# A change to a kernel

A Trainium2 kernel in raw Bass. Each change is traced through the code before it is run; then its result is given, and at the end why.

## The inputs

The reference program's inputs, by name, type and shape:

~~~text
L0_attn_x: float32 [8, 512, 128]
L0_attn_ln_g: float32 [128]
L0_attn_ln_b: float32 [128]
L0_attn_Wq: float32 [128, 128]
L0_attn_bq: float32 [128]
L0_attn_Wk: float32 [128, 128]
L0_attn_bk: float32 [128]
L0_attn_Wv: float32 [128, 128]
L0_attn_bv: float32 [128]
L0_attn_Wp: float32 [128, 128]
L0_attn_Wo: float32 [128, 128]
L0_attn_bo: float32 [128]
L0_attn_u_bias: float32 [16, 8]
L0_attn_v_bias: float32 [16, 8]
L0_ffn_rW: float32 [128, 8]
L0_ffn_rb: float32 [8]
L0_ffn_W1: float32 [8, 128, 512]
L0_ffn_b1: float32 [8, 512]
L0_ffn_W2: float32 [8, 512, 128]
L0_ffn_b2: float32 [8, 128]
L0_ffn_sW1: float32 [2, 128, 512]
L0_ffn_sb1: float32 [2, 512]
L0_ffn_sW2: float32 [2, 512, 128]
L0_ffn_sb2: float32 [2, 128]
L0_c: float32 [8, 128]
L0_wmod: float32 [128, 768]
L1_attn_Wq: float32 [128, 128]
L1_attn_Wk: float32 [128, 128]
L1_attn_Wv: float32 [128, 128]
L1_attn_Wo: float32 [128, 128]
L1_attn_lq1: float32 [8]
L1_attn_lk1: float32 [8]
L1_attn_lq2: float32 [8]
L1_attn_lk2: float32 [8]
L1_ffn_router_w: float32 [8, 128]
L1_ffn_router_b: float32 [8]
L1_ffn_w1: float32 [8, 128, 512]
L1_ffn_b1: float32 [8, 512]
L1_ffn_w2: float32 [8, 512, 128]
L1_ffn_b2: float32 [8, 128]
L1_ffn_gamma: float32 [128]
L1_ffn_beta: float32 [128]
L1_c: float32 [8, 128]
L1_wmod: float32 [128, 768]
~~~

## The kernel

This version passes the check below. Parts that the changes do not touch are left out, as marked.

~~~python
import math
from contextlib import ExitStack
import concourse.bass as bass
from concourse import mybir
F32 = mybir.dt.float32
BF16 = mybir.dt.bfloat16
ALU = mybir.AluOpType
ACT = mybir.ActivationFunctionType
AX_X = mybir.AxisListType.X
P = 128
B = 8
S = 512
D = 128
NB = S // P
HG = 4
GH = 4
DH = 8
NG = B * HG
PARTS = 6
KC = PARTS * DH
KM = 64
Q_PARTS = (0, 0, 1, 1, 0, 2)
K_PARTS = (0, 1, 0, 1, 2, 0)
HID = 512
HC = HID // P
NE = 8
NSH = 2
AW = S + 2
SCALE = DH ** -0.5
BIG = -1.0e30
SQUARE_SUM_LIMIT = 3.402e38
# ... lines 32 to 36 left out
def build(nc, a, out):
    with ExitStack() as ctx:
        def sb(name, shape, dt=F32, scope=ctx):
            return scope.enter_context(nc.sbuf_tensor(name, shape, dt))
# ... lines 41 to 44 left out
        qs_d = dram("qs_d", [NG, KC, GH * S], BF16)
        qv_d = dram("qv_d", [NG, KC, GH * S], BF16)
        ks_d = dram("ks_d", [NG, KC, GH * S], BF16)
        ws_d = dram("ws_d", [HG, KC, GH * 2 * P], BF16)
        vx_d = dram("vx_d", [NG, P, NB * GH * 32])
# ... lines 50 to 52 left out
        o_d = dram("o_d", [NG, 32, GH, S])
        nm_d = dram("nm_d", [NG, GH, S], BF16)
        qs1_d = dram("qs1_d", [NG, KC, GH * S], BF16)
        ks1_d = dram("ks1_d", [NG, KC, GH * S], BF16)
        vx1_d = dram("vx1_d", [NG, P, NB * GH * 32])
        x1t_d = dram("x1t_d", [B, P, S])
        o1_d = dram("o1_d", [NG, GH, 32, S])
        mod_d = dram("mod_d", [2, B, P, 6])
        ident = sb("ident", [P, P])
        identb = sb("identb", [P, P], BF16)
        masks = sb("masks", [P, 4 * P + 2], BF16)
# ... lines 64 to 69 stand in the diff
        tie_low = sb("tie_low", [P, NE * NE])
        ones_row = sb("ones_row", [1, P])
        rot_cos = sb("rot_cos", [P, S])
        rot_sin = sb("rot_sin", [P, S])
        pe_hi = sb("pe_hi", [P, 2 * S], BF16)
        pe_lo = sb("pe_lo", [P, 2 * S], BF16)
        vec = sb("vec", [P, len(VEC)])
# ... lines 77 to 101 left out
        bank = [ctx.enter_context(nc.psum_tensor(n, [P, S], F32))
                for n in ("exp0", "exp1", "expdiag0", "expdiag1", "max0", "max1", "maxdiag", "outsum")]
        exp_bank, expdiag_bank, max_bank = bank[0:2], bank[2:4], bank[4:6]
        maxdiag_bank, out_bank = bank[6], bank[7]
        phase_done = sem("phase_done")
        def barrier(eng, k):
            eng.drain().then_inc(phase_done, 1)
            eng.wait_ge(phase_done, 5 * (k + 1))
        block = ctx.enter_context(nc.Block())
        load_const = sem("load_const")
        load_ffn = sem("load_ffn")
        setup_dve = sem("setup_dve")
# ... lines 114 to 120 stand in the diff
        S_PE = ["mods", "lam"]
        setup_scope = ExitStack()
        wp_rest = sb("wp_rest", [P, 2 * P], F32, setup_scope)
        wp_part = [sb(f"wp_part{i}", [P, 2 * P], BF16, setup_scope) for i in range(3)]
        wpt = sb("wpt", [P, 2 * P], F32, setup_scope)
        wmod = sb("wmod", [P, 2, 6 * P], F32, setup_scope)
        ct = sb("ct", [P, 2, B], F32, setup_scope)
        pe_f = sb("pe_f", [P, 2 * S], F32, setup_scope)
        masks_f = sb("masks_f", [P, 4 * P + 2], F32, setup_scope)
        setup_scope.close()
        const_loads = [(ident[:, :], a["c_ident"]), (masks_f[:, :], a["c_masks"]),
# ... lines 132 to 140 left out
        def setup_sp(sp):
            for dst, src in const_loads:
                sp.dma_start(dst, src).then_inc(load_const, 16)
            for dst, src in ffn_loads:
                sp.dma_start(dst, src).then_inc(load_ffn, 16)
            sp.wait_ge(setup_dve, sat(S_DVE, "gate"))
            for layer in range(2):
                sp.dma_start(mod_d[layer].rearrange("b p m -> p b m"), mod_sb[:, layer]).then_inc(setup_store, 16)
            sp.wait_ge(setup_dve, sat(S_DVE, "wp3"))
# ... lines 150 to 154 left out
        def setup_v(v):
            vec_e = nc.vector
            vec_e.memset(eps_col[:, :], EPS).then_inc(setup_dve, 1)
            vec_e.memset(ones_col[:, :], 1.0).then_inc(setup_dve, 1)
            v.wait_ge(load_const, 16 * len(const_loads))
            vec_e.tensor_tensor(qu_bias[:, :], col["bq"], col["u"], ALU.add).then_inc(setup_dve, 1)
            vec_e.tensor_tensor(qv_bias[:, :], col["bq"], col["v"], ALU.add).then_inc(setup_dve, 1)
# ... lines 162 to 167 stand in the diff
            v.wait_ge(setup_act, sat(S_ACT, "silu_exp"))
            vec_e.tensor_scalar(silu_b[:, :], silu_a[:, :], 1.0, None, ALU.add).then_inc(setup_dve, 1)
            v.wait_ge(setup_dve, sat(S_DVE, "silu_1p"))
            vec_e.reciprocal(silu_a[:, :], silu_b[:, :]).then_inc(setup_dve, 1)
            v.wait_ge(setup_dve, sat(S_DVE, "silu_r"))
            vec_e.tensor_tensor(silu_b[:, :], silu_a[:, :], ct[:, :, :].rearrange("p l b -> p (l b)"),
                                ALU.mult).then_inc(setup_dve, 1)
            v.wait_ge(setup_pe, sat(S_PE, "mods"))
            vec_e.tensor_copy(mod_sb[:, :, :, :],
                              bank[0][:, 0:2 * 6 * B].rearrange("p (l m b) -> p l b m", l=2, m=6)
                              ).then_inc(setup_dve, 1)
            v.wait_ge(setup_dve, sat(S_DVE, "mods"))
            for m in (CA, CB):
                vec_e.tensor_scalar(mod_sb[:, :, :, m], mod_sb[:, :, :, m], 1.0, None, ALU.add).then_inc(setup_dve, 1)
# ... lines 182 to 184 left out
            vec_e.tensor_scalar(g_t, gates, 0.0, 2.0, ALU.is_ge, ALU.mult).then_inc(setup_dve, 1)
            vec_e.scalar_tensor_tensor(out=g_s, in0=gates, scalar=-1.0, in1=gates, op0=ALU.mult,
                                       op1=ALU.max).then_inc(setup_dve, 1)
            v.wait_ge(setup_dve, sat(S_DVE, "abs"))
            vec_e.tensor_scalar(g_s, g_s, 0.25, None, ALU.max).then_inc(setup_dve, 1)
            v.wait_ge(setup_dve, sat(S_DVE, "mag"))
            vec_e.scalar_tensor_tensor(out=gates, in0=g_t, scalar=-1.0, in1=g_s, op0=ALU.add,
                                       op1=ALU.mult).then_inc(setup_dve, 1)
            for i in range(2):
                vec_e.tensor_tensor(lam_t[:, 8 + i * DH:8 + (i + 1) * DH], lam_in[:, 2 * i * DH:(2 * i + 1) * DH],
                                    lam_in[:, (2 * i + 1) * DH:(2 * i + 2) * DH], ALU.mult).then_inc(setup_dve, 1)
            for i in range(2):
                v.wait_ge(setup_dve, sat(S_DVE, f"lam_p{i + 1}"))
                vec_e.tensor_reduce(lam_t[:, i:i + 1], lam_t[:, 8 + i * DH:8 + (i + 1) * DH], AX_X,
                                    ALU.add).then_inc(setup_dve, 1)
            v.wait_ge(setup_act, sat(S_ACT, "lam_e2"))
            vec_e.tensor_tensor(lam_t[:, 4:5], lam_t[:, 3:4], lam_t[:, 2:3], ALU.subtract).then_inc(setup_dve, 1)
            v.wait_ge(setup_dve, sat(S_DVE, "lam_d"))
            vec_e.tensor_scalar(lam_t[:, 5:6], lam_t[:, 4:5], -LAMBDA_INIT, None, ALU.add).then_inc(setup_dve, 1)
            def lam(i, n=1):
                return lam_t[:, i:i + n]
            v.wait_ge(setup_dve, sat(S_DVE, "lam_o"))
            vec_e.scalar_tensor_tensor(out=lam(6), in0=lam(5), scalar=-1.0, in1=lam(5), op0=ALU.mult,
                                       op1=ALU.max).then_inc(setup_dve, 1)
            v.wait_ge(setup_dve, sat(S_DVE, "lam_abs"))
            vec_e.tensor_scalar(lam(6), lam(6), 1.0, None, ALU.max).then_inc(setup_dve, 1)
            v.wait_ge(setup_dve, sat(S_DVE, "lam_max"))
            vec_e.reciprocal(lam_out[:, 0:1], lam(6)).then_inc(setup_dve, 1)
            v.wait_ge(setup_dve, sat(S_DVE, "lam_s"))
            vec_e.tensor_tensor(lam(7), lam_out[:, 0:1], lam_out[:, 0:1], ALU.mult).then_inc(setup_dve, 1)
            vec_e.tensor_tensor(lam_out[:, 1:2], lam_out[:, 0:1], lam(5), ALU.mult).then_inc(setup_dve, 1)
            v.wait_ge(setup_dve, sat(S_DVE, "lam_sq"))
            vec_e.tensor_scalar(lam_out[:, 2:3], lam(7), SQUARE_SUM_LIMIT / 16, None, ALU.mult).then_inc(setup_dve, 1)
            vec_e.tensor_scalar(lam_out[:, 3:4], lam(7), EPS, 1e-19, ALU.mult, ALU.max).then_inc(setup_dve, 1)
            v.wait_ge(setup_pe, sat(S_PE, "lam"))
            vec_e.tensor_copy(lam_cols[:, :], bank[1][:, 0:4]).then_inc(setup_dve, 1)
            src = wpt
            for i in range(3):
                vec_e.tensor_copy(wp_part[i][:, :], src[:, :]).then_inc(setup_dve, 1)
                if i < 2:
                    v.wait_ge(setup_dve, sat(S_DVE, f"wp{i + 1}"))
                    vec_e.tensor_tensor(wp_rest[:, :], src[:, :], wp_part[i][:, :], ALU.subtract).then_inc(setup_dve, 1)
                    v.wait_ge(setup_dve, sat(S_DVE, f"wr{i + 1}"))
                src = wp_rest
        def setup_g(g):
            for count in counts:
                g.sem_inc(count.sem, count.credit)
        def setup_a(act):
            act.wait_ge(load_const, 16 * len(const_loads))
            nc.scalar.activation(silu_a[:, :], ct[:, :, :].rearrange("p l b -> p (l b)"), ACT.Exp,
                                 scale=-1.0).then_inc(setup_act, 1)
            for i in range(2):
                act.wait_ge(setup_dve, sat(S_DVE, f"lam_s{i + 1}"))
                nc.scalar.activation(lam_t[:, 2 + i:3 + i], lam_t[:, i:i + 1], ACT.Exp).then_inc(setup_act, 1)
        def setup_t(pe):
            pe.wait_ge(load_const, 16 * len(const_loads))
            pe.wait_ge(setup_dve, sat(S_DVE, "silu"))
            for layer in range(2):
                for m in range(6):
                    c0 = (layer * 6 + m) * B
                    mm = nc.tensor.matmul(bank[0][:, c0:c0 + B], wmod[:, layer, m * P:(m + 1) * P],
                                          silu_b[:, layer * B:(layer + 1) * B], start=True, stop=True)
            mm.then_inc(setup_pe, 1)
            pe.wait_ge(setup_dve, sat(S_DVE, "lam_eps"))
            nc.tensor.matmul(bank[1][:, 0:4], ones_row[:, :], lam_out[:, :], start=True, stop=True).then_inc(setup_pe, 1)
        heads_scope = ExitStack()
        qs = [sb(f"qs{i}", [KM + 1, GH, S], BF16, heads_scope) for i in range(2)]
        ks = [sb(f"ks{i}", [KM + 1, GH, S], BF16, heads_scope) for i in range(2)]
        qvs = [sb(f"qvs{i}", [KC, GH, S], BF16, heads_scope) for i in range(2)]
        wps = [sb(f"wps{i}", [KC, GH, 2 * P], BF16, heads_scope) for i in range(2)]
# ... lines 255 to 276 left out
        def one(ap, b):
            return ap[b] if isinstance(b, int) else ap[bass.ds(b, 1)].squeeze(0)
        def groups(ap, b):
            return ap[HG * b:HG * (b + 1)] if isinstance(b, int) else ap[bass.ds(HG * b, HG)]
        def store_stack(sp, dst, b, parts, order, done):
            for slot in range(PARTS):
                sp.dma_start(groups(dst, b)[:, slot * DH:(slot + 1) * DH].rearrange("g d (h n) -> g (d h) n", h=GH),
# ... lines 284 to 286 left out
        class Count:
            def __init__(self, name):
                self.sem, self.credit = sem(name), CREDIT
                counts.append(self)
            def at(self, value):
                return value + self.credit
# ... lines 293 to 296 left out
            def at(self, step, b):
                return self.credit * (b + 1) + self.steps.index(step) + 1
        class Layernorm:
# ... lines 300 to 304 left out
            def mean(self, src, pe_steps):
                nc.tensor.matmul(self.stat[:, :], mean_w[:, :], src[:, :], start=True, stop=True).then_inc(pe_steps.sem, 1)
# ... lines 307 to 313 left out
            def log(self, act, tag, b, pe_steps, act_steps, eps=None):
                act.wait_ge(pe_steps.sem, pe_steps.at(f"{tag}_var", b))
                nc.scalar.activation(self.log_var[:, :], self.stat[:, :], ACT.Ln,
                                     bias=eps_col[:, :] if eps is None else eps).then_inc(act_steps.sem, 1)
            def exp(self, act, tag, b, act_steps):
                act.wait_ge(act_steps.sem, act_steps.at(f"{tag}_log", b))
                nc.scalar.activation(self.rstd[:, :], self.log_var[:, :], ACT.Exp, scale=-0.5).then_inc(act_steps.sem, 1)
# ... lines 321 to 323 left out
            def center(self, v, tag, b, src, pe_steps, dve_steps):
                v.wait_ge(pe_steps.sem, pe_steps.at(f"{tag}_mean", b))
                nc.vector.tensor_tensor(self.centered[:, :], src[:, :], self.stat[:, :], ALU.subtract).then_inc(dve_steps.sem, 1)
# ... lines 327 to 329 left out
            def affine(self, v, tag, b, dst, mul, add, dve_steps):
                v.wait_ge(dve_steps.sem, dve_steps.at(f"{tag}_norm", b))
                nc.vector.tensor_scalar(dst[:, :], self.normed[:, :], mul, add, ALU.mult, ALU.add).then_inc(dve_steps.sem, 1)
        ln0 = Layernorm("ln0_", bank[6])
        ln1 = Layernorm("ln1_", bank[7])
        def split_part(queue, eng, i, src, parts, remainder, steps, tag, b):
            if i:
                src = remainder
                queue.wait_ge(steps.sem, steps.at(f"{tag}_r{i}", b))
            eng.tensor_tensor(parts[i][:, :], src[:, :], ones_col[:, :].broadcast_to([P, S]), ALU.mult).then_inc(steps.sem, 1)
            if i < 2:
                queue.wait_ge(steps.sem, steps.at(f"{tag}_{i + 1}", b))
                eng.tensor_tensor(remainder[:, :], src[:, :], parts[i][:, :], ALU.subtract).then_inc(steps.sem, 1)
# ... lines 343 to 422 left out
        def proj_v(v):
# ... lines 424 to 434 left out
            def biases(b):
                v.wait_ge(p2_pe.sem, p2_pe.at("q", b))
                ve.tensor_scalar(qu[:, :], bank[0][:, :], qu_bias[:, :], None, ALU.add).then_inc(p2_dve.sem, 1)
                v.wait_ge(p2_pool.sem, p2_pool.at("qv_3", b - 1))
                ve.tensor_scalar(qv[:, :], bank[0][:, :], qv_bias[:, :], None, ALU.add).then_inc(p2_dve.sem, 1)
                v.wait_ge(p2_pe.sem, p2_pe.at("k", b))
                ve.tensor_scalar(kt[:, :], bank[1][:, :], col["bk"], None, ALU.add).then_inc(p2_dve.sem, 1)
# ... lines 442 to 485 left out
        def proj_pool(g):
            def split_weights(e, count):
                ones = ones_col[:, :].broadcast_to([P, HID])
# ... lines 489 to 491 left out
                for i, (hi_e, lo_e, whole_e) in enumerate((up_parts, down_parts)):
                    nc.gpsimd.tensor_tensor(hi_e, whole_e, ones, ALU.mult).then_inc(weight_parts.sem, 1)
# ... lines 494 to 542 left out
        def proj_t(pe):
            def turn(b):
                pe.wait_ge(x_loaded.sem, x_loaded.at(16 * (b + 1)))
                pe.wait_ge(p0_dve.sem, p0_dve.at("x_t", b - 1))
                for t in range(NB):
                    mm = nc.tensor.transpose(bank[4][:, t * P:(t + 1) * P], x_tok[:, t, :], ident[:, :])
# ... lines 549 to 560 left out
            def project_v(b):
                pe.wait_ge(p2_act.sem, p2_act.at("v_x", b - 1))
                nc.tensor.matmul(bank[2][:, :], w0[:, 2 * P:3 * P], xn[:, :], start=True, stop=True).then_inc(p2_pe.sem, 1)
                for t in range(NB):
                    nc.tensor.matmul(bank[3][:, t * P:(t + 1) * P], xn[:, t * P:(t + 1) * P], w0[:, 3 * P:4 * P],
                                     start=True, stop=False)
                    mm = nc.tensor.matmul(bank[3][:, t * P:(t + 1) * P], ones_row[:, :], rows[:, 0:P],
# ... lines 568 to 597 left out
        def layer0_heads():
# ... lines 599 to 692 left out
            def pe_max(pe, n, r, par, h, ib):
                item = n_rot + h * NB + ib
                dst = max_bank[item % 2]
# ... lines 696 to 698 left out
                i0 = ib * P
# ... lines 700 to 706 left out
                if ib < NB - 1:
                    nc.tensor.matmul(dst[:, i0 + P:S], a_hi[par][:, h, i0 + 1:i0 + P + 1], pe_hi[:, i0 + P:S],
                                     start=False, stop=False, skip_group_check=True)
                    nc.tensor.matmul(dst[:, i0 + P:i0 + P + 1], identb[:, :], corner, start=False, stop=False,
                                     skip_group_check=True)
                nc.tensor.matmul(dst[:, 0:i0 + P], a_hi[par][:, h, i0:i0 + P], pe_hi[:, S:S + i0 + P],
                                 start=False, stop=False, skip_group_check=True)
                nc.tensor.matmul(dst[:, i0:i0 + P], identb[:, :], mask_low, start=False, stop=True,
                                 skip_group_check=True).then_inc(max_ready.sem, 1)
# ... lines 716 to 718 left out
                mm = nc.tensor.matmul(dia, identb[:, :], mask_up, start=False, stop=True)
                if ib == NB - 1:
                    mm.then_inc(diag_ready.sem, 1)
            def pe_max_rows(pe, n):
                pe.wait_ge(max_padded.sem, max_padded.at(n + 1))
                pe.wait_ge(neg_max_ready.sem, neg_max_ready.at(n))
                for ib in range(NB):
                    mm = nc.tensor.matmul(maxdiag_bank[:, ib * P:(ib + 1) * P], max_pad[:, ib, :], identb[:, :],
                                          start=True, stop=True)
                mm.then_inc(max_turned.sem, 1)
            def pe_exp(pe, g, par, jb, h):
                u = jb * GH + h
                dst = exp_bank[u % 2]
                j0 = jb * P
# ... lines 733 to 736 left out
                def position(out_ap, table, cols, stop=False):
                    for pe_part, a_part in ((pe_hi, a_hi), (pe_hi, a_lo), (pe_lo, a_hi)):
                        mm = nc.tensor.matmul(out_ap, pe_part[:, table + j0:table + j0 + P], a_part[par][:, h, cols],
# ... lines 740 to 746 left out
                nc.tensor.matmul(dst[:, j0:j0 + P], identb[:, :], mask_t_low, start=False, stop=True,
                                 skip_group_check=True).then_inc(exp_ready.sem, 1)
# ... lines 749 to 753 left out
                mm = nc.tensor.matmul(dia, identb[:, :], mask_t_up, start=False, stop=True, skip_group_check=True)
                if h == GH - 1:
                    mm.then_inc(expdiag_ready.sem, 1)
            def pe_pv(pe, g, r, par, jb):
# ... lines 758 to 765 left out
                for h in range(GH):
                    mm = nc.tensor.matmul(out_bank[32 * h:32 * h + 32, jb * P:(jb + 1) * P], val[par][:, jb, h, :],
                                          prob_diag[jb % 2][:, h, :], start=False, stop=(jb == NB - 1),
                                          skip_group_check=True)
# ... lines 770 to 869 left out
            def act_group(act, g):
                for jb in range(NB):
                    for h in range(GH):
# ... lines 873 to 876 left out
                        nc.scalar.activation(prob[jb % 2][:, h, :], exp_bank[u % 2][:, :], ACT.Exp,
                                             scale=SCALE).then_inc(exp_used.sem, 1)
# ... lines 879 to 1003 left out
        def ffn_v(v):
# ... lines 1005 to 1033 left out
            def router(b):
# ... lines 1035 to 1051 left out
                ve.tensor_tensor(gt_v, gt_v, eq_v, ALU.add).then_inc(f1_dve.sem, 1)
                v.wait_ge(f1_dve.sem, f1_dve.at("cmp", b))
                ve.tensor_reduce(rank[:, :, :], cmp_gt[:, :, :, :], AX_X, ALU.add).then_inc(f1_dve.sem, 1)
# ... lines 1055 to 1060 left out
                ve.tensor_reduce(raw_sum[:, :], w_tok[:, :, :], AX_X, ALU.add).then_inc(f1_dve.sem, 1)
# ... lines 1062 to 1090 left out
            def shared(b):
# ... lines 1092 to 1094 left out
                ve.tensor_scalar(moe[:, :], bank[4][:, :], sh_bias[:, :], 1.0 / NSH, ALU.add, ALU.mult).then_inc(f2_dve.sem, 1)
# ... lines 1096 to 1102 left out
            def residual2(b):
                v.wait_ge(summed.sem, summed.at(NE * (b + 1)))
                v.wait_ge(x2_stored.sem, x2_stored.at(16 * b))
                ve.scalar_tensor_tensor(out=x2[:, :], in0=moe[:, :], scalar=mod_kept[:, GB:GB + 1], in1=x1_kept[:, :],
                                        op0=ALU.mult, op1=ALU.add).then_inc(f2_dve.sem, 1)
# ... lines 1108 to 1179 left out
        def ffn_pool(g):
            def den_merge(b):
# ... lines 1182 to 1184 left out
                nc.gpsimd.tensor_tensor(den[:, :], den[:, :], wgt[:, 1, :], ALU.add).then_inc(f1_pool.sem, 1)
# ... lines 1186 to 1190 left out
            def add(b, i):
# ... lines 1192 to 1195 left out
                nc.gpsimd.tensor_tensor(moe[:, :], moe[:, :], term[i % 2][:, :], ALU.add).then_inc(summed.sem, 1)
# ... lines 1197 to 1211 left out
        def ffn_a(act):
            def merge(b):
                for i, name in enumerate(("arg_a", "arg_b")):
                    act.wait_ge(f1_dve.sem, f1_dve.at(name, b))
                    nc.scalar.activation(wgt[:, i, :], arg[:, i, :], ACT.Exp, scale=SCALE).then_inc(f1_act.sem, 1)
            def router(b):
                act.wait_ge(f1_dve.sem, f1_dve.at("below", b))
                nc.scalar.activation(raw[:, :, :], raw[:, :, :], ACT.Exp).then_inc(f1_act.sem, 1)
# ... lines 1220 to 1225 left out
            def values(b):
                act.wait_ge(f3_pe.sem, f3_pe.at("v_x", b))
                act.wait_ge(v1_stored.sem, v1_stored.at(16 * b))
                for t in range(NB):
                    src = bank[7][:, t * P:(t + 1) * P].rearrange("p (g h d) -> p g h d", g=HG, h=2)
# ... lines 1231 to 1261 left out
        def ffn_t(pe):
# ... lines 1263 to 1270 left out
            def down(b, i):
# ... lines 1272 to 1283 left out
                for c in range(HC):
# ... lines 1285 to 1291 left out
                    mm = nc.tensor.matmul(out_ap, w_hi, lo, start=False, stop=(c == HC - 1 and i != 0))
                mm.then_inc(down_done.sem, 1)
# ... lines 1294 to 1299 left out
            def router(b):
                pe.wait_ge(f1_dve.sem, f1_dve.at("c_mod", b))
                for t in range(NB):
                    nc.tensor.matmul(bank[6][:, t * NE:(t + 1) * NE], ht[:, t * P:(t + 1) * P], router_w[:, :],
                                     start=True, stop=False)
                    mm = nc.tensor.matmul(bank[6][:, t * NE:(t + 1) * NE], ones_row[:, :], rows[:, P:P + NE],
                                          start=False, stop=True)
                mm.then_inc(f1_pe.sem, 1)
            def turn_weights(b):
                pe.wait_ge(f1_dve.sem, f1_dve.at("w_tok", b))
                for t in range(NB):
                    mm = nc.tensor.transpose(bank[6][0:NE, t * P:(t + 1) * P], w_tok[:, t, :], ident[:, :])
                mm.then_inc(f1_pe.sem, 1)
# ... lines 1313 to 1322 left out
            def project_v(b):
                pe.wait_ge(f3_dve.sem, f3_dve.at("k", b))
                for t in range(NB):
                    mm = nc.tensor.matmul(bank[7][:, t * P:(t + 1) * P], h2[:, t * P:(t + 1) * P], w1w[:, 2 * P:3 * P],
                                          start=True, stop=True)
                mm.then_inc(f3_pe.sem, 1)
# ... lines 1329 to 1361 left out
                    turn_weights(ahead)
            def last(b):
                mean_d(b)
                ln1.var(pe, "d", b, f3_act, f3_pe)
                project_q(b)
                project_k(b)
# ... lines 1368 to 1383 stand in the diff
        H1_INIT = 1 + H1_BUFS * (2 + GH)
        h1_loaded = [Count(f"h1_loaded{i}") for i in range(H1_BUFS)]
        h1_max_ready = Count("h1_max_ready")
        h1_max_used = Count("h1_max_used")
        h1_padded = Count("h1_padded")
        h1_turned = Count("h1_turned")
        h1_negated = Count("h1_negated")
# ... lines 1391 to 1400 stand in the diff
            return g + 1, (k + 1) % H1_BUFS, r + (k + 1) // H1_BUFS
        def h1_sp(sp):
            def load(g, k):
                for dst, src in ((q_h1, qs1_d), (k_h1, ks1_d)):
                    sp.dma_start(dst[k][0:KC].rearrange("k h n -> k (h n)"), one(src, g)).then_inc(h1_loaded[k].sem, 16)
                sp.dma_start(val_h1[k][:, :, :, :].rearrange("p t h d -> p (t h d)"), one(vx1_d, g)).then_inc(h1_loaded[k].sem, 16)
            def group(g, k, r):
                sp.wait_ge(h1_copied.sem, h1_copied.at(g + 1))
                sp.dma_start(one(o1_d, g), out_sb1[:, :]).then_inc(h1_stored.sem, 16)
                if not isinstance(g, int):
                    sp.wait_ge(h1_pv_done.sem, h1_pv_done.at(NB * (g + 1)))
                    load(g + H1_BUFS, k)
            sp.wait_ge(h1_init, H1_INIT)
            for k in range(H1_BUFS):
                load(k, k)
            with sp.Fori(0, NG // H1_BUFS - 1) as r:
                for k in range(H1_BUFS):
                    group(H1_BUFS * r + k, k, r)
            for k in range(H1_BUFS):
                group(NG - H1_BUFS + k, k, NG // H1_BUFS - 1)
            sp.wait_ge(h1_stored.sem, h1_stored.at(16 * NG))
# ... lines 1422 to 1461 stand in the diff
                ahead = following(g, k, r)
                m = 0
                for s in range(UNITS):
                    if ahead is not None:
                        for _ in range(min(2 - s % 2, UNITS - m)):
# ... lines 1467 to 1475 stand in the diff
            pe.wait_ge(h1_init, H1_INIT)
            for m in range(UNITS):
                max_unit(0, 0, 0, m)
            turn_maxima(0)
            for k in range(H1_BUFS):
                group(k, k, 0, first=(k == 0))
            with pe.Fori(1, NG // H1_BUFS - 1) as r:
                for k in range(H1_BUFS):
                    group(H1_BUFS * r + k, k, r)
            r = NG // H1_BUFS - 1
            for k in range(H1_BUFS):
                group(H1_BUFS * r + k, k, r)
            values(NG - 1, H1_BUFS - 1, NB - 1)
        def h1_v(v):
            ve = nc.vector
# ... lines 1491 to 1520 stand in the diff
                    negatives(ahead[0], ahead[1])
            ve.memset(max_pad1[:, :, :], 0.0).then_inc(h1_init, 1)
            for k in range(H1_BUFS):
                ve.memset(q_h1[k][:, :, :], 0.0).then_inc(h1_init, 1)
                ve.memset(k_h1[k][:, :, :], 0.0).then_inc(h1_init, 1)
# ... lines 1526 to 1533 stand in the diff
            for k in range(H1_BUFS):
                group(k, k, 0, first=(k == 0))
            with v.Fori(1, NG // H1_BUFS - 1) as r:
                for k in range(H1_BUFS):
                    group(H1_BUFS * r + k, k, r)
# ... lines 1539 to 1554 stand in the diff
        num2, den2 = [tsb(f"num2_{i}", [P, S]) for i in range(2)], [tsb(f"den2_{i}", [P, S]) for i in range(2)]
        rec2 = [tsb(f"rec2_{i}", [P, S]) for i in range(2)]
        diff, diff_normed, limited = tsb("diff", [P, S]), tsb("diff_normed", [P, S]), tsb("limited", [P, S])
        x3, x3_kept, x3_late, x4 = tsb("x3", [P, S]), tsb("x3_kept", [P, S]), tsb("x3_late", [P, S]), tsb("x4", [P, S])
        modt, modt_out = tsb("modt", [P, 6]), tsb("modt_out", [P, 6])
        h3 = tsb("h3", [P, S])
        act_hid = tsb("act_hid", [P, HC, S])
# ... lines 1562 to 1584 left out
        def tail_sp(sp):
# ... lines 1586 to 1614 left out
            with sp.Fori(TAIL_STAGES - 1, B) as t:
# ... lines 1616 to 1619 left out
        def tail_v(v):
# ... lines 1621 to 1624 left out
            def merge(b):
# ... lines 1626 to 1633 left out
                ve.scalar_tensor_tensor(out=diff[:, :], in0=num2[1][:, :], scalar=lam_cols[:, 1:2], in1=num2[0][:, :],
                                        op0=ALU.mult, op1=ALU.add).then_inc(t0_dve.sem, 1)
# ... lines 1636 to 1643 left out
            def residual3(b):
# ... lines 1645 to 1648 left out
                ve.scalar_tensor_tensor(out=x3[:, :], in0=bank[6][:, :], scalar=modt[:, GA:GA + 1], in1=xt[:, :],
                                        op0=ALU.mult, op1=ALU.add).then_inc(t2_dve.sem, 1)
# ... lines 1651 to 1658 left out
            def expert(b):
                v.wait_ge(t3_pe.sem, t3_pe.at("down", b))
                ve.scalar_tensor_tensor(out=ffn_out[:, :], in0=bank[7][:, :], scalar=col["l1_b2"], in1=h3[:, :],
                                        op0=ALU.add, op1=ALU.add).then_inc(t3_dve.sem, 1)
# ... lines 1663 to 1665 left out
            def residual4(b):
# ... lines 1667 to 1670 left out
                ve.scalar_tensor_tensor(out=x4[:, :], in0=final[:, :], scalar=modt_out[:, GB:GB + 1],
                                        in1=x3_late[:, :], op0=ALU.mult, op1=ALU.add).then_inc(t4_dve.sem, 1)
# ... lines 1673 to 1707 left out
        def tail_a(act):
# ... lines 1709 to 1712 left out
            def output(b):
                act.wait_ge(t5_pe.sem, t5_pe.at("out", b))
                act.wait_ge(out_done.sem, out_done.at(16 * b))
                nc.scalar.copy(out_tok[:, :, :].rearrange("p t d -> p (t d)"), bank[5][:, :]).then_inc(t5_act.sem, 1)
            def body(_, norm_of, project_of, expert_of, final_of, out_of):
# ... lines 1718 to 1730 left out
                if norm_of is not None:
                    ln2.log(act, "o", norm_of, t1_pe, t1_act, eps=lam_cols[:, 3:4])
# ... lines 1733 to 1746 left out
            with act.Fori(TAIL_STAGES - 1, B) as t:
# ... lines 1748 to 1750 left out
        def tail_t(pe):
# ... lines 1752 to 1764 left out
            def down(b):
                pe.wait_ge(t4_act.sem, t4_act.at("f_log", b - 1))
                for c in range(HC):
                    pe.wait_ge(t3_act.sem, t3_act.at(f"relu{c}", b))
                    mm = nc.tensor.matmul(bank[7][:, :], down1_w[:, c, :], act_hid[:, c, :], start=(c == 0),
                                          stop=(c == HC - 1))
                mm.then_inc(t3_pe.sem, 1)
            def turn(b):
                pe.wait_ge(t4_dve.sem, t4_dve.at("x4", b))
                pe.wait_ge(t5_act.sem, t5_act.at("out", b - 1))
                for t in range(NB):
                    mm = nc.tensor.transpose(bank[5][:, t * P:(t + 1) * P], x4[:, t * P:(t + 1) * P], ident[:, :])
                mm.then_inc(t5_pe.sem, 1)
# ... lines 1778 to 1802 left out
            with pe.Fori(TAIL_STAGES - 1, B) as t:
# ... lines 1804 to 1847 left out
        def _(g):
            setup_g(g)
            barrier(g, 0)
            proj_pool(g)
            barrier(g, 1)
            h0[3](g)
# ... lines 1854 to 1859 stand in the diff
            setup_a(act)
            barrier(act, 0)
            proj_a(act)
            barrier(act, 1)
            h0[4](act)
            barrier(act, 2)
# ... lines 1866 to 1870 left out
def shape_constants():
# ... lines 1872 to 1886 left out
    masks = np.concatenate([low.T, up.T, low, up, corner_t, corner], axis=1)
    group, head = i // 32, i % GH
    e = np.arange(NE)
    return {
        "c_ident": np.eye(P, dtype=f32), "c_masks": masks.astype(f32),
        "c_mean": np.full((P, P), 1.0 / D, f32),
        "c_headones": ((group[:, None] == group) & (head[:, None] == head)).astype(f32),
        "c_head16": ((i[:, None] // 16 == i // 16) / 16.0).astype(f32),
        "c_tie": np.tile((e[None, :] < e[:, None]).reshape(1, -1), (P, 1)).astype(f32),
        "c_ones": np.ones((1, P), f32), "c_cos": cos.astype(f32), "c_sin": sin.astype(f32), "c_pe": pe.astype(f32),
# ... lines 1897 to 1941 left out
~~~

## The check

Each version is built for the chip and then run in the instruction-level simulator with its race detector on. The run must end, and the outputs must be finite and agree with the reference within bounds. A version can fail by a data race, a semaphore race, a deadlock, NaN or inf, wrong values, a read of memory that it has not written, or a refusal by the build. The simulator fills memory that was never written with NaN and refuses most reads of bytes that still belong to an earlier tile.

## Change 1, to the kernel above

~~~diff
--- before.py
+++ after.py
@@ -64,6 +64,7 @@
         mask_t_low, mask_t_up = masks[:, 0:P], masks[:, P:2 * P]
         mask_low, mask_up = masks[:, 2 * P:3 * P], masks[:, 3 * P:4 * P]
         corner_t, corner = masks[:, 4 * P:4 * P + 1], masks[:, 4 * P + 1:4 * P + 2]
+        mask_tail = sb("mask_tail", [P, S], BF16)
         mean_w = sb("mean_w", [P, P])
         head_ones = sb("head_ones", [P, P])
         head16_mean = sb("head16_mean", [P, P])
@@ -114,7 +115,7 @@
         setup_act = sem("setup_act")
         setup_pe = sem("setup_pe")
         setup_store = sem("setup_store")
-        S_DVE = ["eps", "ones", "bias_u", "bias_v", "bias_sh", "identb", "masks", "pe_hi", "pe_lo", "silu_1p", "silu_r", "silu",
+        S_DVE = ["eps", "ones", "bias_u", "bias_v", "bias_sh", "identb", "masks", "tail_zero", "tail", "pe_hi", "pe_lo", "silu_1p", "silu_r", "silu",
                  "mods", "plus_ca", "plus_cb", "sign", "abs", "mag", "gate", "lam_p1", "lam_p2", "lam_s1", "lam_s2",
                  "lam_d", "lam_o", "lam_abs", "lam_max", "lam_s", "lam_sq", "lam_ns", "lam_thr", "lam_eps", "lam_cols", "wp1", "wr1", "wp2", "wr2", "wp3"]
         S_ACT = ["silu_exp", "lam_e1", "lam_e2"]
@@ -162,6 +163,8 @@
             vec_e.tensor_tensor(sh_bias[:, :], col["sb2a"], col["sb2b"], ALU.add).then_inc(setup_dve, 1)
             vec_e.tensor_copy(identb[:, :], ident[:, :]).then_inc(setup_dve, 1)
             vec_e.tensor_copy(masks[:, :], masks_f[:, :]).then_inc(setup_dve, 1)
+            vec_e.memset(mask_tail[:, 0:S - P], 0.0).then_inc(setup_dve, 1)
+            vec_e.tensor_copy(mask_tail[:, S - P:S], masks_f[:, 2 * P:3 * P]).then_inc(setup_dve, 1)
             vec_e.tensor_copy(pe_hi[:, :], pe_f[:, :]).then_inc(setup_dve, 1)
             v.wait_ge(setup_dve, sat(S_DVE, "pe_hi"))
             vec_e.tensor_tensor(pe_lo[:, :], pe_f[:, :], pe_hi[:, :], ALU.subtract).then_inc(setup_dve, 1)
@@ -1368,16 +1371,18 @@
                 project_v(b)
             three_stages(pe, stage1, last, both)
         H1_BUFS = 4
-        EXP_BANKS = 2
-        MAX_BANKS = 4
+        EXP_BANKS = 4
+        MAX_BANKS = 3
+        KP = 2 * KC
         h1_scope = ExitStack()
-        q_h1 = [sb(f"q_h1{i}", [KM + GH, GH, S], BF16, h1_scope) for i in range(H1_BUFS)]
-        k_h1 = [sb(f"k_h1{i}", [KM + GH, GH, S], BF16, h1_scope) for i in range(H1_BUFS)]
+        q_h1 = [sb(f"q_h1{i}", [KP + GH, GH, S], BF16, h1_scope) for i in range(H1_BUFS)]
+        k_h1 = [sb(f"k_h1{i}", [KP + GH, GH, S], BF16, h1_scope) for i in range(H1_BUFS)]
         val_h1 = [sb(f"val_h1{i}", [P, NB, GH, 32], F32, h1_scope) for i in range(H1_BUFS)]
-        prob_h1 = [sb(f"prob_h1{i}", [P, GH, S], F32, h1_scope) for i in range(2)]
+        prob_h1 = [sb(f"prob_h1{i}", [P, GH, S - i * P], F32, h1_scope) for i in range(NB)]
+        junk_h1 = [sb(f"junk_h1{i}", [P, S], BF16, h1_scope) for i in range(MAX_BANKS)]
         row_max1 = sb("row_max1", [P, GH, NB], F32, h1_scope)
         max_pad1 = sb("max_pad1", [P, NB, P], BF16, h1_scope)
-        neg_max1 = sb("neg_max1", [KM + GH, S], BF16, h1_scope)
+        neg_max1 = sb("neg_max1", [KP + GH, S], BF16, h1_scope)
         out_sb1 = sb("out_sb1", [P, S], F32, h1_scope)
         h1_scope.close()
         h1_init = sem("h1_init")
@@ -1391,10 +1396,20 @@
         h1_neg_max = Count("h1_neg_max")
         h1_exp_ready = Count("h1_exp_ready")
         h1_exp_used = Count("h1_exp_used")
+        h1_cut = Count("h1_cut")
         h1_pv_done = Count("h1_pv_done")
         h1_copied = Count("h1_copied")
         h1_stored = Count("h1_stored")
         UNITS = NB * GH
+        exp_ring1, max_ring1 = bank[0:4], bank[4:7]
+        turn_bank1 = max_ring1[UNITS % MAX_BANKS]
+        def due_at(queue, count, value):
+            due = count.at(value)
+            if isinstance(due, int):
+                return due
+            reg = queue.alloc_register()
+            queue.reg_mov(reg, due)
+            return queue.snap(reg)
         def following(g, k, r):
             if isinstance(g, int) and g + 1 >= NG:
                 return None
@@ -1422,40 +1437,38 @@
         def h1_t(pe):
             def max_unit(n, k, r, m):
                 h, ib = m // NB, m % NB
-                dst = bank[EXP_BANKS + m % MAX_BANKS]
+                dst = max_ring1[m % MAX_BANKS]
                 if m == 0:
                     pe.wait_ge(h1_loaded[k].sem, h1_loaded[k].at(48 * (r + 1)))
-                pe.wait_ge(h1_max_used.sem, h1_max_used.at(UNITS * n + m - MAX_BANKS + 1))
+                if m == 1:
+                    pe.wait_ge(h1_negated.sem, h1_negated.at(n))
+                else:
+                    pe.wait_ge(h1_max_used.sem, h1_max_used.at(UNITS * n + (m - 2 if m > 2 else -m // 2)))
                 i0, w = ib * P, (ib + 1) * P
-                nc.tensor.matmul(dst[:, 0:w], q_h1[k][0:KC, h, i0:w], k_h1[k][0:KC, h, 0:w], start=True, stop=False,
-                                 skip_group_check=True)
-                nc.tensor.matmul(dst[:, i0:w], identb[:, :], mask_low, start=False, stop=True,
-                                 skip_group_check=True).then_inc(h1_max_ready.sem, 1)
+                nc.tensor.matmul(dst[:, 0:w], q_h1[k][0:KP, h, i0:w], k_h1[k][0:KP, h, 0:w], start=True, stop=True
+                                 ).then_inc(h1_max_ready.sem, 1)
             def turn_maxima(n):
                 pe.wait_ge(h1_padded.sem, h1_padded.at(n + 1))
-                pe.wait_ge(h1_negated.sem, h1_negated.at(n))
                 for ib in range(NB):
-                    mm = nc.tensor.matmul(bank[6][:, ib * P:(ib + 1) * P], max_pad1[:, ib, :], identb[:, :],
+                    mm = nc.tensor.matmul(turn_bank1[:, ib * P:(ib + 1) * P], max_pad1[:, ib, :], identb[:, :],
                                           start=True, stop=True)
                 mm.then_inc(h1_turned.sem, 1)
             def exp_unit(g, k, u):
                 jb, h = u // GH, u % GH
-                dst, j0 = bank[u % EXP_BANKS], (u // GH) * P
+                dst, j0 = exp_ring1[u % EXP_BANKS], (u // GH) * P
                 if u == 0:
                     pe.wait_ge(h1_neg_max.sem, h1_neg_max.at(g + 1))
                 pe.wait_ge(h1_exp_used.sem, h1_exp_used.at(UNITS * g + u - EXP_BANKS + 1))
-                nc.tensor.matmul(dst[:, j0:S], k_h1[k][:, h, j0:j0 + P], q_h1[k][:, h, j0:S], start=True, stop=False,
-                                 skip_group_check=True)
-                nc.tensor.matmul(dst[:, j0:j0 + P], identb[:, :], mask_t_low, start=False, stop=True,
-                                 skip_group_check=True).then_inc(h1_exp_ready.sem, 1)
+                nc.tensor.matmul(dst[:, j0:S], k_h1[k][:, h, j0:j0 + P], q_h1[k][:, h, j0:S], start=True, stop=True
+                                 ).then_inc(h1_exp_ready.sem, 1)
             def values(g, k, jb):
-                pe.wait_ge(h1_exp_used.sem, h1_exp_used.at(UNITS * g + GH * (jb + 1)))
+                pe.wait_ge(h1_cut.sem, h1_cut.at(NB * g + jb + 1))
                 if jb == 0:
                     pe.wait_ge(h1_copied.sem, h1_copied.at(g))
                 j0 = jb * P
                 for h in range(GH):
                     mm = nc.tensor.matmul(out_bank[32 * h:32 * h + 32, j0:S], val_h1[k][:, jb, h, :],
-                                          prob_h1[jb % 2][:, h, j0:S], start=(jb == 0), stop=(jb == NB - 1),
+                                          prob_h1[jb][:, h, :], start=(jb == 0), stop=(jb == NB - 1),
                                           skip_group_check=True)
                 mm.then_inc(h1_pv_done.sem, 1)
             def group(g, k, r, first=False):
@@ -1467,9 +1480,9 @@
                             max_unit(*ahead, m)
                             m += 1
                     exp_unit(g, k, s)
-                    if s == 1 and not first:
+                    if s == 3 and not first:
                         values(g - 1, (k - 1) % H1_BUFS, NB - 1)
-                    if s % GH == 1 and s > GH:
+                    if s % GH == 3 and s > GH:
                         values(g, k, s // GH - 1)
                     if s == 11 and ahead is not None:
                         turn_maxima(ahead[0])
@@ -1491,30 +1504,28 @@
             def row_maxima(n, h):
                 for ib in range(NB):
                     m = h * NB + ib
-                    v.wait_ge(h1_max_ready.sem, h1_max_ready.at(UNITS * n + m + 1))
-                    ve.tensor_reduce(row_max1[:, h, ib:ib + 1], bank[EXP_BANKS + m % MAX_BANKS][:, 0:(ib + 1) * P], AX_X,
-                                     ALU.max).then_inc(h1_max_used.sem, 1)
+                    w, src = (ib + 1) * P, max_ring1[m % MAX_BANKS]
+                    due = due_at(v, h1_max_ready, UNITS * n + m + 1)
+                    v.wait_ge(h1_init, H1_INIT)
+                    v.wait_ge(h1_max_ready.sem, due)
+                    ve.tensor_tensor_reduce(out=junk_h1[m % MAX_BANKS][:, 0:w], in0=src[:, 0:w], in1=mask_tail[:, S - w:S],
+                                            scale=1.0, scalar=-3.0e38, op0=ALU.add, op1=ALU.max,
+                                            accum_out=row_max1[:, h, ib:ib + 1]).then_inc(h1_max_used.sem, 1)
             def negatives(n, k):
                 v.wait_ge(h1_max_used.sem, h1_max_used.at(UNITS * (n + 1)))
-                ve.tensor_copy(max_pad1[:, :, KM:KM + GH].rearrange("p t h -> p h t"), row_max1[:, :, :]).then_inc(h1_padded.sem, 1)
+                ve.tensor_copy(max_pad1[:, :, KP:KP + GH].rearrange("p t h -> p h t"), row_max1[:, :, :]).then_inc(h1_padded.sem, 1)
                 v.wait_ge(h1_turned.sem, h1_turned.at(n + 1))
                 v.wait_ge(h1_neg_max.sem, h1_neg_max.at(n))
-                ve.tensor_scalar(neg_max1[KM:KM + GH, :], bank[6][KM:KM + GH, :], -1.0, None,
+                ve.tensor_scalar(neg_max1[KP:KP + GH, :], turn_bank1[KP:KP + GH, :], -1.0, None,
                                  ALU.mult).then_inc(h1_negated.sem, 1)
                 v.wait_ge(h1_negated.sem, h1_negated.at(n + 1))
                 v.wait_ge(h1_exp_ready.sem, h1_exp_ready.at(UNITS * (n - 1) + 1))
-                ve.tensor_copy(q_h1[k][KM:KM + GH, :, :], neg_max1[KM:KM + GH, :].unsqueeze(1).broadcast_to([GH, GH, S])
+                ve.tensor_copy(q_h1[k][KP:KP + GH, :, :], neg_max1[KP:KP + GH, :].unsqueeze(1).broadcast_to([GH, GH, S])
                                ).then_inc(h1_neg_max.sem, 1)
-            def sums(g):
-                v.wait_ge(h1_pv_done.sem, h1_pv_done.at(NB * (g + 1)))
-                v.wait_ge(h1_stored.sem, h1_stored.at(16 * g))
-                ve.tensor_copy(out_sb1[:, :], out_bank[:, :]).then_inc(h1_copied.sem, 1)
             def group(g, k, r, first=False):
                 ahead = following(g, k, r)
                 if ahead is not None:
                     row_maxima(ahead[0], 0)
-                if not first:
-                    sums(g - 1)
                 if ahead is not None:
                     for h in range(1, GH):
                         row_maxima(ahead[0], h)
@@ -1526,8 +1537,8 @@
             v.wait_ge(h1_init, 1 + 2 * H1_BUFS)
             for k in range(H1_BUFS):
                 for h in range(GH):
-                    ve.tensor_copy(k_h1[k][KM:KM + GH, h, :],
-                                   identb[KM:KM + GH, KM + h:KM + h + 1].broadcast_to([GH, S])).then_inc(h1_init, 1)
+                    ve.tensor_copy(k_h1[k][KP:KP + GH, h, :],
+                                   identb[KP:KP + GH, KP + h:KP + h + 1].broadcast_to([GH, S])).then_inc(h1_init, 1)
             for h in range(GH):
                 row_maxima(0, h)
             negatives(0, 0)
@@ -1539,16 +1550,38 @@
             r = NG // H1_BUFS - 1
             for k in range(H1_BUFS):
                 group(H1_BUFS * r + k, k, r)
-            sums(NG - 1)
+        def h1_g(q):
+            def cut(g, jb):
+                blk = prob_h1[jb][:, :, 0:P]
+                due = due_at(q, h1_exp_used, UNITS * g + GH * (jb + 1))
+                q.wait_ge(h1_init, H1_INIT)
+                q.wait_ge(h1_exp_used.sem, due)
+                nc.gpsimd.affine_select(blk, blk, [[0, GH], [1, P]], ALU.is_ge, zero, base=0, channel_multiplier=-1
+                                        ).then_inc(h1_cut.sem, 1)
+            zero = q.to_reg(0.0)
+            q.wait_ge(h1_init, H1_INIT)
+            with q.Fori(0, NG) as g:
+                for jb in range(NB):
+                    cut(g, jb)
         def h1_a(act):
-            with act.Fori(0, NG) as g:
+            def sums(g):
+                act.wait_ge(h1_pv_done.sem, h1_pv_done.at(NB * (g + 1)))
+                act.wait_ge(h1_stored.sem, h1_stored.at(16 * g))
+                nc.scalar.copy(out_sb1[:, :], out_bank[:, :]).then_inc(h1_copied.sem, 1)
+            def group(g, first=False):
                 for u in range(UNITS):
                     jb, h = u // GH, u % GH
+                    if u == 6 and not first:
+                        sums(g - 1)
                     if h == 0:
-                        act.wait_ge(h1_pv_done.sem, h1_pv_done.at(NB * g + jb - 1))
+                        act.wait_ge(h1_pv_done.sem, h1_pv_done.at(NB * (g - 1) + jb + 1))
                     act.wait_ge(h1_exp_ready.sem, h1_exp_ready.at(UNITS * g + u + 1))
-                    nc.scalar.activation(prob_h1[jb % 2][:, h, jb * P:S], bank[u % EXP_BANKS][:, jb * P:S], ACT.Exp,
+                    nc.scalar.activation(prob_h1[jb][:, h, :], exp_ring1[u % EXP_BANKS][:, jb * P:S], ACT.Exp,
                                          scale=SCALE).then_inc(h1_exp_used.sem, 1)
+            group(0, first=True)
+            with act.Fori(1, NG) as g:
+                group(g)
+            sums(NG - 1)
         tail_scope = ExitStack()
         def tsb(name, shape, dt=F32):
             return sb(name, shape, dt, tail_scope)
@@ -1854,6 +1887,7 @@
             barrier(g, 2)
             ffn_pool(g)
             barrier(g, 3)
+            h1_g(g)
             barrier(g, 4)
         @block.scalar
         def _(act):
~~~

### Trace

1. Hunks in order.
   - `mask_tail` [128, 512] bf16 is added, persistent, 1024 B per partition.
   - `S_DVE` gains "tail_zero" and "tail"; `setup_v` gains a memset and a copy.
   - The max ring becomes banks 4 to 6 and the exp ring banks 0 to 3. `KP` = 96 replaces `KM` = 64 in h1. `prob_h1` becomes four buffers, `junk_h1` three.
   - `h1_cut`, `turn_bank1` and `due_at` are new.
   - PE: waits are renumbered, mask matmuls are dropped, and `values` waits on `h1_cut`.
   - DVE: `tensor_tensor_reduce` replaces the reduce, and `sums` leaves.
   - Pool gains `h1_g`. ACT gains `sums` and new `prob` waits.

2. Setup list. Issue order is identb, masks, memset, tail copy, pe_hi, matching "identb", "masks", "tail_zero", "tail", "pe_hi". Later `sat` names shift together. The copy reads `masks_f` after the `load_const` wait. The memset covers columns 0:384 and the copy 384:512, so every byte is written; barriers precede h1.

3. Does the mask land on the right columns? For ib=0, w=128 and `mask_tail[:, 384:512]` meets scores 0:128. For ib=3, w=512: zeros meet 0:384 and `low` meets 384:512. The source `masks_f[:, 2*P:3*P]` is the old `mask_low`. Alignment holds.

4. Rows at `KP`. DMA fills rows 0:48, and rows 48:96 come from the full memsets of `q_h1` and `k_h1`, so `0:KP` adds products of zeros. Rows 96:100 of k get the one-hot identity columns; rows 96:100 of q get the negated maxima. Partition 96 is a quadrant start. `H1_INIT` = 1+4*6 = 25 equals 1+8+16 increments. `max_pad1` columns 96:100 turn into output rows 96:100, which `negatives` reads.

5. Max ring, n general.
   - m=0 uses bank 4, last used by m=15; it waits for used 16n.
   - m=1 uses bank 5, which held the turn (16%3=1); it waits negated(n), after DVE read the turn of n-1.
   - m=2 uses bank 6, last used by m=14, count 16n-1; `-m//2` gives -1.
   - m=3 waits 16n+1, the end of m=0; m=15 waits 16n+13, the end of m=12.
   The turn waits `h1_padded` at n+1, after all 16 uses, so bank 5 is empty. Its removed `h1_negated` wait is supplied by m=1 of the same n, earlier on PE.

6. Are junk writes unordered on DVE? Unit m writes junk m%3 after `h1_max_ready` m+1. PE raised that only after seeing used ≥ m-2, which is m-3 complete. For m=0, 1, 2 the waits in step 5 cover units 15, 13, 14. `row_max1` of n+1 is overwritten only after PE passed `h1_padded` in `turn_maxima(n)`, earlier on its queue. Ordered.

7. Legality of the reduce: one PSUM input (fp32) and one SBUF input, both from partition 0, so the Trainium skill's PSUM page limit of one PSUM tensor input on VectorE holds. Output is SBUF bf16, accumulator fp32. The maximum starts from -3.0e38, below -1e30 plus a score, and every row has an unmasked entry.

8. PE issue count: s=0 issues 2, s=1 issues 1, so 15 after s=9 and 16 at s=10. The turn at s=11 follows all. The m=1 wait on negated(g+1) depends on `negatives(g)`, whose turn was issued in the previous group, so no cycle there.

9. Exp ring: u reuses the bank of u-4 and waits 16g+u-3, exactly that use. At u=0 this means unit 13 of g-1, whose bank is 0. PE writes j0:S, and ACT reads the same range.

10. Probability buffers. ACT writes `prob_h1[jb]`, widths 512, 384, 256 and 128. Pool waits `h1_exp_used` 16g+4(jb+1), then edits the first 128 columns in place. PE waits `h1_cut` 4g+jb+1 and reads. The next group's ACT write waits `h1_pv_done` 4(g-1)+jb+1, exactly `values(g-1, jb)`. At g=0 that is -3..0, less negative than the existing -15 at `UNITS * (n - 1) + 1`. `values` sees ACT's writes through Pool's wait.

11. Is the select the right triangle? Partition is j, free index is i within the block, and i-j ≥ 0 is kept, so causal entries stay and j>i becomes zero. Pool touches SBUF only. The exponential of a non-causal score less the causal maximum might be large; overflow needs a scaled gap above about 88. The filled output discards it, but the input range is not printed, so some risk stays.

12. Out bank. PE issues `values(g-1,3)` at s=3 and `values(g,0)` at s=7, which waits copied(g). ACT does `sums(g-1)` before u=6: it needs exp units 0 to 5 and pv_done 4g. PE's s=4..7 need at most used 16g+4, reached before u=6. No cycle. ACT at u=12 needs pv_done 4g, issued at s=3. The last `values(NG-1, ., 3)` needs cut 4*NG, and the final `sums` waits 4*NG. Bank 7 is read by ACT only after pv_done and written at jb=0 only after copied.

13. SP reloads slot k after copied(g+1) and pv_done 4(g+1). The latter implies that cut, exp and the score reads of g finished, `val_h1[k]` included. `out_sb1` is rewritten after stored 16g.

14. Pool phase: `h1_g` lies between barriers 3 and 4. `h1_cut` enters `counts` at build, so `setup_g` credits it. 32 trips × 4 cuts = 128 increments, the number PE waits for.

15. Registers: `due_at` allocates in a `Fori` trace. In DVE's loop, 4 groups × 16 units = 64 `alloc_register` calls; on Pool 4 and `zero`. No printed line frees them. Whether the builder reuses dead registers is not shown and the Trainium skill does not say. This is the main open risk for a refusal. The snapped value comes straight after its move and from a fresh register, so it is not stale.

16. Space: probabilities grow from 16384 to 20480 B, junk adds 3072, the tail mask 1024, about 8 KiB in h1. The listed h1 buffers come to about 68.6 KiB, while other phases grow by 1 KiB; totals are not formable.

17. Weighing: every ring, buffer and trip count closes. The riskiest new access is Pool's in-place edit of `prob_h1`, closed by `h1_exp_used` before it and `h1_cut` after it. Register use and exponential overflow remain possible but unshown. The forecast is that the version passes.

Verdict before the run: it passes the check (chance of passing: 72 in 100).

### Result

The version produced NaN or inf.

~~~text
NonfiniteError: dt.float32@exp0_set:[[512, 128], [1, 512]]_acted has 19 nonfinite elements, 0.02899169921875%
~~~

## Trying a fix

Step 11 named this risk. 19 of the 128 × 512 `exp0` elements, 0.029 %, are nonfinite after the `jb` = 0 activation. `h1_cut` comes too late, so `mask_t_low` must enter the bank before `ACT.Exp`. Raising the maximum instead could underflow causal rows.

~~~diff
--- before.py
+++ after.py
@@ -1460,6 +1460,8 @@
                     pe.wait_ge(h1_neg_max.sem, h1_neg_max.at(g + 1))
                 pe.wait_ge(h1_exp_used.sem, h1_exp_used.at(UNITS * g + u - EXP_BANKS + 1))
-                nc.tensor.matmul(dst[:, j0:S], k_h1[k][:, h, j0:j0 + P], q_h1[k][:, h, j0:S], start=True, stop=True
-                                 ).then_inc(h1_exp_ready.sem, 1)
+                nc.tensor.matmul(dst[:, j0:S], k_h1[k][:, h, j0:j0 + P], q_h1[k][:, h, j0:S], start=True, stop=False,
+                                 skip_group_check=True)
+                nc.tensor.matmul(dst[:, j0:j0 + P], identb[:, :], mask_t_low, start=False, stop=True,
+                                 skip_group_check=True).then_inc(h1_exp_ready.sem, 1)
             def values(g, k, jb):
                 pe.wait_ge(h1_cut.sem, h1_cut.at(NB * g + jb + 1))
~~~

The pair of matmuls is the one of the passing kernel: each non-causal score in the diagonal block gets a large negative term, and its exponential is 0. The increment sits on the second matmul, so `h1_exp_ready` still counts one per unit and no buffer grows. Pool's select then rewrites zeros and keeps its place in the ordering. The remaining risk is a race or a wrong value later in h1 that the early stop hid; the recounted rings make that unlikely. Chance of passing: 84 in 100.

The patched version passed the check.

The pass confirms that masking before `ACT.Exp` removes the nonfinite values and that no second fault that this check finds was hidden; the patched version was not run on a chip. It cures the fault but gives up part of the change, the dropped exp mask matmul. By the code, the select in `h1_g` now only rewrites zeros with zeros, so it looks removable, but `values` could then no longer wait on `h1_cut`, and its last call, `values(NG - 1, H1_BUFS - 1, NB - 1)`, would have to wait on `h1_exp_used` again, because it sees ACT's last writes only through Pool's wait.

## Why change 1 failed

The deciding rule is the fp32 range, worked out from the code: exp overflows above about 88.7. With SCALE = 8 ** -0.5, about 0.354, a score more than about 251 above the subtracted maximum gives inf. Before the change, the matmul with `mask_t_low` in `exp_unit` drove the cut scores far below that maximum.

On a chip the cut selects zero over the inf if the select does not multiply; how it fills is not shown, and no run shows it.

The trace in hindsight. Step 11 reached the place and named the mechanism, "overflow needs a scaled gap above about 88", then set it aside because "The filled output discards it". The check fails on NaN or inf in an activation's own result, so a later fill cannot save it. The removed `mask_t_low` lines in the diff showed that nothing bounds the other scores before `Exp`. The input range is not printed, so overflow could be judged a serious risk, not proved. Step 17 ranked it as merely "possible but unshown" and called Pool's edit the riskiest access.

Step 15 called registers the main open risk for a refusal; the failing version was built and ran, and the patched version passes with every `due_at` call in place.

Step 9 miscounted the unit: by the code's numbering the wait at u=0 covers unit 12 of g-1, which uses bank 0, while unit 13 uses bank 1; the wait itself is right. Step 16 gave about 68.6 KiB, but the listed h1 buffers come to 68,672 B, about 67.1 KiB.

To carry over. When a causal mask moves from before an exponential to after it while the subtracted maximum still covers only permitted entries, bound the masked scores against fp32 overflow, because the check also rejects an inf that a later select discards.
